# A change to a kernel

A Trainium2 kernel in raw Bass. Each change is traced through the code before it is run; then its result is given, and at the end why.

## The inputs

The reference program's inputs, by name, type and shape:

~~~text
L0_attn_hidden_states: float32 [2, 512, 256]
L0_attn_Wq: float32 [256, 256]
L0_attn_Wk: float32 [256, 256]
L0_attn_Wv: float32 [256, 256]
L0_attn_Wo: float32 [256, 256]
L0_attn_o_norm_w: float32 [16]
L0_ffn_gate_w: float32 [256, 8]
L0_ffn_w_gate: float32 [8, 256, 176]
L0_ffn_w_up: float32 [8, 256, 176]
L0_ffn_w_down: float32 [8, 176, 256]
L0_ffn_sw_gate: float32 [256, 352]
L0_ffn_sw_up: float32 [256, 352]
L0_ffn_sw_down: float32 [352, 256]
L1_attn_Wl: float32 [256, 320]
L1_attn_bl: float32 [320]
L1_attn_Wr: float32 [256, 320]
L1_attn_br: float32 [320]
L1_attn_conv_w: float32 [4, 1, 320]
L1_attn_conv_b: float32 [320]
L1_attn_Wa: float32 [320, 320]
L1_attn_ba: float32 [320]
L1_attn_Wi: float32 [320, 320]
L1_attn_bi: float32 [320]
L1_attn_lam: float32 [320]
L1_attn_Wo: float32 [320, 256]
L1_attn_bo: float32 [256]
L1_ffn_select_weight: float32 [8, 256, 8]
L1_ffn_select_mean_diff: float32 [8, 256]
L1_ffn_imp_center: float32 [8]
L1_ffn_imp_slope: float32 [8]
L1_ffn_lora_update: float32 [8, 256, 8]
L1_ffn_lora_degen: float32 [8, 256, 8]
L1_ffn_bias_w: float32 [8, 256]
L1_ffn_debias_w: float32 [8, 256]
~~~

## The kernel

This version passes the check below. Parts that the changes do not touch are left out, as marked.

~~~python
from contextlib import ExitStack
import numpy as np
import concourse.bass as bass
from concourse import mybir
ALU = mybir.AluOpType
ACT = mybir.ActivationFunctionType
AX = mybir.AxisListType
F32 = mybir.dt.float32
F32R = mybir.dt.float32r
BF16 = mybir.dt.bfloat16
P = 128
B, S, D = 2, 512, 256
T = B * S // P
TB = S // P
KD = D // P
LN_EPS = 1e-5
NEG = -1e30
H, DH, BLK, TOPK = 16, 16, 32, 4
# ... lines 19 to 26 left out
CH = ECH + SCH
EROW = E + 8 - EK
HALVES = 2
STEPS = HALVES * CH
# ... lines 31 to 35 left out
SLOTS = 4
HID = 320
HT = -(-HID // P)
# ... lines 39 to 54 left out
PREP_SLOT = [0, 8]
# ... lines 56 to 58 left out
A_SLOT = 16
PASS_SLOTS = B * NG * LOADS // 2
MAX_SLOTS = [A_SLOT + PASS_SLOTS // B, A_SLOT + PASS_SLOTS]
B_SLOT = A_SLOT + PASS_SLOTS
SUM_SLOT = [[B_SLOT + (w * LOADS + r) // 2 + 1 for r in LAST_LOAD] for w in range(B * NG)]
# ... lines 64 to 69 stand in the diff
def spread(ap, axis, n):
    v = ap.unsqueeze(axis)
    shape = list(v.shape)
    shape[axis] = n
# ... lines 74 to 81 left out
    def sem(self, name):
        return self.ctx.enter_context(self.nc.semaphore(name))
def chain(eng, sem):
    done = [0]
    def link(ins):
        done[0] += 1
        ins.then_inc(sem, 1)
        eng.wait_ge(sem, done[0])
    return link
def split_matmul(pe, out, l_hi, l_lo, r_hi, r_lo, start, stop, skip=False):
    pe.matmul(out, l_hi, r_hi, start=start, stop=False, skip_group_check=skip)
    pe.matmul(out, l_hi, r_lo, start=False, stop=False, skip_group_check=skip)
    return pe.matmul(out, l_lo, r_hi, start=False, stop=stop, skip_group_check=skip)
def layer0(nc, a, x1, cst):
    ctx = ExitStack()
    with ctx:
# ... lines 98 to 103 left out
        x = xn = x1
        xh = m.sb("xh", [P, KD, T * P], F32R)
        xl = m.sb("xl", [P, KD, T * P], F32R)
# ... lines 107 to 109 left out
        KS = m.sb("KS", [P, H, T * P], BF16)
# ... lines 111 to 120 left out
        wr = m.sb("wr", [P, 2, 3, 256])
        wh = m.sb("wh", [P, 3, 3, 256], F32R)
# ... lines 123 to 156 left out
        gb = m.sb("gb", [P, 512])
        gh = m.sb("gh", [P, 2, 512], F32R)
# ... lines 159 to 166 left out
        wo_h = m.sb("wo_h", [P, KD, D], F32R)
        wo_l = m.sb("wo_l", [P, KD, D], F32R)
        bank = [m.ps(f"bank{i}") for i in range(8)]
        bank_b = [bank[i][:, :].bitcast(BF16) for i in range(8)]
        parts_dram = nc.dram_tensor("parts_dram", (B, 2, 3, D, S), BF16, kind="Internal").ap()
        bias_dram = nc.dram_tensor("bias_dram", (B, D, S), BF16, kind="Internal").ap()
        max_dram = nc.dram_tensor("max_dram", (B, 3 * H, S), BF16, kind="Internal").ap()
        x_in = [m.sem(f"x_in{b}") for b in range(B)]
        sem_wp, sem_wo, sem_const, x_again = (m.sem(n) for n in ("wp_in", "wo_in", "const_in", "x_again"))
# ... lines 176 to 178 left out
        xT_ready, xh_ready, xl_ready = m.sem("xT_ready"), m.sem("xh_ready"), m.sem("xl_ready")
# ... lines 180 to 193 left out
        w_in = [m.sem("w_in0"), m.sem("w_in1")]
        wh_ready, wl_ready = m.sem("wh_ready"), m.sem("wl_ready")
        G_ready, U_ready, th_ready, G_read, g_ready, gh_ready, gl_ready, down_done = (
            m.sem(n) for n in ("G_ready", "U_ready", "th_ready", "G_read", "g_ready", "gh_ready", "gl_ready",
                               "down_done"))
        y_read = m.sem("y_read")
        A_ready, A_read, max_ready, maxT_ready, maxT_read, max_out = (
            m.sem(n) for n in ("A_ready", "A_read", "max_ready", "maxT_ready", "maxT_read", "max_out"))
        B_ready, P_ready, PV_done, oT_ready, oTT_ready, ob_ready = (
# ... lines 203 to 209 stand in the diff
        def unit_of(u):
            return u // (NG * TB), (u // TB) % NG, u % TB
        xr = KS[:, 4:12, 0:S].bitcast(F32)
        yth = QS[:, 0:8, 0:S].bitcast(F32)
# ... lines 214 to 216 left out
        def _(sp):
# ... lines 218 to 268 left out
            sp.dma_start(xr, a["x"].rearrange("(t p) d -> p t d", p=P)).then_inc(x_again, 16)
        @block.gpsimd
        def _(pool):
# ... lines 272 to 279 left out
            for b in range(B):
                tb = slice(b * TB, (b + 1) * TB)
# ... lines 282 to 284 left out
            pool.tensor_tensor(wp_l[:, :, :], wp[:, :, :], wp_h[:, :, :].bitcast(F32), ALU.subtract).then_inc(wpl_ready, 1)
            def split_chunk(s):
                pool.wait_ge(wh_ready, s + 1)
                if s >= 3:
                    pool.wait_ge(down_done, s - 2)
                pool.tensor_tensor(wl[:, s % 3, :, :], wr[:, s % 2, :, :], wh[:, s % 3, :, :].bitcast(F32),
                                   ALU.subtract).then_inc(wl_ready, 1)
            def inverse_roots(w):
                pool.wait_ge(rms_in, w + 1)
                pool.tensor_tensor(small[:, 2, :, :], small[:, 1, :, :],
# ... lines 295 to 310 stand in the diff
                pool.tensor_tensor(qkr[:, t, :], rot_a[:, t % 2, :], rot_b[:, t % 2, :],
                                   ALU.add).then_inc(rope_ready, 1)
            for s in range(STEPS):
                if s + 1 < STEPS:
                    split_chunk(s + 1)
                slot(s * SLOTS)
                slot(s * SLOTS + 1)
                pool.wait_ge(gh_ready, s + 1)
                if s >= 2:
                    pool.wait_ge(down_done, s - 1)
                pool.tensor_tensor(gl[:, s % 2, :], gb[:, :], gh[:, s % 2, :].bitcast(F32),
                                   ALU.subtract).then_inc(gl_ready, 1)
                if s == WO_STEP:
                    pool.wait_ge(woh_ready, 1)
                    pool.tensor_tensor(wo_l[:, :, :], wo[:, :, :], wo_h[:, :, :].bitcast(F32),
# ... lines 326 to 335 stand in the diff
                if s >= 2:
                    act.wait_ge(wh_ready, s - 1)
                    act.wait_ge(wl_ready, s - 1)
                act.dma_start(wr[:, s % 2, :, :], a["w_chunks"][s % CH]).then_inc(w_in[s % 2], 16)
# ... lines 340 to 342 left out
            act.copy(wp_h[:, :, :], wp[:, :, :]).then_inc(wph_ready, 1)
            for n in range(2 * B):
                b, c = n // 2, n % 2
                act.wait_ge(xT_ready, n + 1)
                act.copy(xh[:, c, b * S:(b + 1) * S], bank[n][:, :]).then_inc(xh_ready, 1)
            def values(t):
# ... lines 349 to 351 left out
                act.copy(V[:, t, :, 0:DH], vg[:, 0:D].rearrange("p (h d) -> p h d", d=DH))
                act.copy(lg[:, t, :], vg[:, D:D + E]).then_inc(vg_read, 1)
            def split_chunk(s):
                act.wait_ge(w_in[s % 2], 16 * (s // 2 + 1))
                if s >= 3:
                    act.wait_ge(down_done, s - 2)
                act.copy(wh[:, s % 3, :, :], wr[:, s % 2, :, :]).then_inc(wh_ready, 1)
            def bias_rows(b):
# ... lines 360 to 362 left out
                act.copy(biasT[:, :, :].rearrange("p f t -> p (f t)"), bank_b[2][:, :]).then_inc(biasT_read, 1)
# ... lines 364 to 367 left out
            act.activation(rt[:, 1, :, :], rt[:, 0, :, :], ACT.Exp).then_inc(e_out, 1)
            def half_silu(n):
                act.wait_ge(PV_done, NG * TB)
                act.wait_ge(y_read, 2 * (n + 1))
                act.activation(yth[:, n * TB:(n + 1) * TB, :], y[:, n * TB:(n + 1) * TB, :], ACT.Tanh,
                               scale=0.5).then_inc(yth_ready, 1)
            def slot(q):
                for b in range(B):
                    if PREP_SLOT[b] <= q < PREP_SLOT[b] + 4:
                        k = q - PREP_SLOT[b]
                        n = 4 * b + k
                        act.wait_ge(qkT_ready, n + 1)
                        if b:
                            act.wait_ge(gate_ready, 1)
                            act.wait_ge(kmb_ready, 2)
                            act.wait_ge(R1_ready, 4)
                        act.copy(X[:, k, :], bank[n % 2][:, :]).then_inc(X_ready, 1)
                        if n >= 4:
# ... lines 386 to 391 stand in the diff
                        bias_rows(b)
                    if q == MAX_SLOTS[b] + 1:
                        act.wait_ge(maxT_ready, b + 1)
                        act.copy(msT[:, b, :], bank_b[2][0:48, 0:512]).then_inc(maxT_read, 1)
                if not B_SLOT <= q < B_SLOT + PASS_SLOTS:
                    return
                if q == B_SLOT:
                    act.wait_ge(wol_ready, 1)
                for k in (2 * (q - B_SLOT), 2 * (q - B_SLOT) + 1):
                    j, heads = exp_loads(0)[k % LOADS]
                    n = (S - j * P) * len(heads)
                    act.wait_ge(B_ready, k + 1)
                    if k >= 8:
                        act.wait_ge(PV_done, (k - 8) // LOADS * TB + exp_loads(0)[(k - 8) % LOADS][0] + 1)
                    act.activation(PT[:, k % 8, 0:n], bank[k % 2][:, 0:n], ACT.Exp,
                                   scale=float(DH) ** -0.5).then_inc(P_ready, 1)
            for s in range(STEPS):
                act.wait_ge(G_ready, s + 1)
                if s >= 1:
                    act.wait_ge(G_read, s)
                act.activation(th[:, :], bank[3][:, :], ACT.Tanh, scale=0.5).then_inc(th_ready, 1)
                if s == 0:
# ... lines 414 to 428 stand in the diff
                    act.wait_ge(sem_wo, 16)
                    act.copy(wo_h[:, :, :], wo[:, :, :]).then_inc(woh_ready, 1)
                if s == YTH_STEP:
                    half_silu(0)
            for q in range(STEPS * SLOTS, SLOT_END):
                slot(q)
            half_silu(1)
            for n in range(2 * B):
                act.wait_ge(onT_ready, n + 1)
                act.copy(xh[:, n % 2, (n // 2) * S:(n // 2 + 1) * S], bank[n][:, :]).then_inc(onh_ready, 1)
        @block.vector
        def _(dve):
            link = chain(dve, dve_step)
            for b in range(B):
# ... lines 443 to 449 left out
                tb = slice(b * TB, (b + 1) * TB)
                dve.tensor_scalar(ve[:, tb], mv[:, tb, 1], LN_EPS, None, ALU.add).then_inc(var_ready, 1)
            for b in range(B):
                dve.wait_ge(rstd_ready, b + 1)
                for t in range(b * TB, (b + 1) * TB):
                    dve.tensor_scalar(xn[:, t, :], x[:, t, :], mv[:, t, 0:1], rstd[:, t:t + 1],
                                      ALU.subtract, ALU.mult).then_inc(xn_ready, 1)
            for n in range(2 * B):
                b, c = n // 2, n % 2
                dve.wait_ge(xh_ready, n + 1)
                dve.tensor_tensor(xl[:, c, b * S:(b + 1) * S], bank[n][:, :],
                                  xh[:, c, b * S:(b + 1) * S].bitcast(F32), ALU.subtract).then_inc(xl_ready, 1)
# ... lines 462 to 475 left out
            def key_means_and_rest(b, k):
# ... lines 477 to 483 left out
                dve.tensor_tensor(R1[:, n % 2, :], X[:, k, :], parts[n % 4][:, 0, :],
                                  ALU.subtract).then_inc(R1_ready, 1)
# ... lines 486 to 492 left out
            def gates_in(b):
                for i in range(1, TB):
# ... lines 495 to 499 left out
                    dve.tensor_tensor(gates[:, i - 1, :, 0:NBLK],
                                      bank[(i - 1) // 2][:, o:o + H * NBLK].rearrange("p (h n) -> p h n", n=NBLK),
                                      spread(gate_add[:, i, :], 1, H), ALU.add).then_inc(gate_read, 1)
# ... lines 503 to 517 left out
            def router_in():
                dve.wait_ge(vg_read, T)
                link(dve.tensor_reduce(rm[:, 0, :], lg[:, :, :], AX.X, ALU.max))
                dve.tensor_tensor(rt[:, 0, :, :], lg[:, :, :], spread(rm[:, 0, :], 2, E), ALU.subtract).then_inc(e_in, 1)
            def router_out():
# ... lines 523 to 538 left out
                dve.tensor_tensor(cs[:, :, 2 * E:3 * E], rt[:, 3, :, :], cs[:, :, E:2 * E],
                                  ALU.subtract).then_inc(comb_ready, 1)
# ... lines 541 to 548 left out
            def maxima_parts(b):
# ... lines 550 to 555 left out
                dve.tensor_tensor(ms[:, tb, 2, :], mr[:, 1, :, :], ms[:, tb, 1, :],
                                  ALU.subtract).then_inc(max_ready, 1)
# ... lines 558 to 590 left out
            def slot(q):
                for b in range(B):
                    if PREP_SLOT[b] <= q < PREP_SLOT[b] + 4:
                        key_means_and_rest(b, q - PREP_SLOT[b])
                    if q == GATE_SLOT[b]:
                        gates_in(b)
                    for i in range(1, TB):
                        if q == SELECT_SLOTS[b][i - 1]:
                            if i == 1:
                                select(b * TB)
                            select(b * TB + i)
                if A_SLOT <= q < A_SLOT + PASS_SLOTS:
                    for k in (2 * (q - A_SLOT), 2 * (q - A_SLOT) + 1):
                        head_maxima(k)
                for b in range(B):
                    if q + 1 == MAX_SLOTS[b]:
                        maxima_parts(b)
                for w in range(B * NG):
                    if q == SUM_SLOT[w][-1]:
                        out_rows(w)
                if out_unit(q, 0) is not None:
                    out_tokens(out_unit(q, 0))
                if out_unit(q, 2) is not None:
                    rms_sums(out_unit(q, 2))
                if out_unit(q, 4) is not None:
                    rms_scale(out_unit(q, 4))
            def take_y(n):
                dve.wait_ge(down_done, (n + 1) * CH)
                for k in range(2):
                    dve.tensor_copy(y[:, n * TB + 2 * k:n * TB + 2 * k + 2, :],
                                    bank[6 + k][:, :].rearrange("p (t d) -> p t d", d=D)).then_inc(y_read, 1)
            def silu_y(n):
                dve.wait_ge(yth_ready, n + 1)
                half = y[:, n * TB:(n + 1) * TB, :]
                link(dve.scalar_tensor_tensor(out=half, in0=yth[:, n * TB:(n + 1) * TB, :], scalar=1.0, in1=half,
                                              op0=ALU.add, op1=ALU.mult))
# ... lines 627 to 630 left out
            for s in range(STEPS):
                c = s % CH
                dve.wait_ge(th_ready, s + 1)
                if s >= 1:
                    dve.wait_ge(g_ready, s)
                dve.scalar_tensor_tensor(out=s2[:, :], in0=th[:, :], scalar=1.0, in1=bank[3][:, :],
                                         op0=ALU.add, op1=ALU.mult).then_inc(G_read, 1)
                slot(s * SLOTS)
                dve.wait_ge(U_ready, s + 1)
                dve.wait_ge(G_read, s + 1)
                if s >= 1:
                    dve.wait_ge(gh_ready, s)
                    dve.wait_ge(gl_ready, s)
                if c < ECH:
                    link(dve.scalar_tensor_tensor(out=uv[:, :], in0=s2[:, :], scalar=0.5, in1=bank[4][:, :],
                                                  op0=ALU.mult, op1=ALU.mult))
                    dve.tensor_tensor(gb[:, :], uv[:, :], bank[5][:, :], ALU.mult).then_inc(g_ready, 1)
# ... lines 648 to 653 stand in the diff
                    take_y(0)
                if s == YTH_STEP + 1:
                    silu_y(0)
            take_y(1)
            for q in range(STEPS * SLOTS, SLOT_END):
                slot(q)
            if OUT_SLOT[-1] + 2 >= max(SLOT_END, STEPS * SLOTS):
                rms_sums(B * NG - 1)
            if OUT_SLOT[-1] + 4 >= max(SLOT_END, STEPS * SLOTS):
                rms_scale(B * NG - 1)
            for n in range(2 * B):
                dve.wait_ge(onh_ready, n + 1)
# ... lines 666 to 679 stand in the diff
            for n in range(2 * B):
                b, c = n // 2, n % 2
                for i in range(TB):
                    pe.wait_ge(xn_ready, b * TB + i + 1)
# ... lines 684 to 687 left out
            def project(t):
                pe.wait_ge(xl_ready, 2 * (t // TB + 1))
# ... lines 690 to 692 left out
                for c in range(KD):
                    ins = split_matmul(pe, bank[4 + t % 2][:, :], xh[:, c, tokens(t)], xl[:, c, tokens(t)],
                                       wp_h[:, c, 0:512], wp_l[:, c, 0:512], c == 0, c == KD - 1)
                ins.then_inc(qk_ready, 1)
                for c in range(KD):
                    ins = split_matmul(pe, bank[6 + t % 2][:, 0:264], xh[:, c, tokens(t)], xl[:, c, tokens(t)],
                                       wp_h[:, c, 512:776], wp_l[:, c, 512:776], c == 0, c == KD - 1)
# ... lines 700 to 739 left out
            pe.wait_ge(xl_ready, 2 * B)
# ... lines 741 to 799 left out
            def transpose_out(q):
                pe.wait_ge(oT_ready, q + 1)
                pe.wait_ge(g_ready, min(OUT_SLOT[q] // SLOTS + 1, STEPS))
# ... lines 803 to 805 left out
            def gate_product(s):
                part = slice(s // CH * S, (s // CH + 1) * S)
# ... lines 808 to 815 left out
            def up_product(s):
                n, c = s // CH, s % CH
                part = slice(n * S, (n + 1) * S)
                w = s % 3
                if s >= 1:
                    pe.wait_ge(g_ready, s)
# ... lines 822 to 824 left out
                if c < ECH:
                    if any(q < s * SLOTS for q in OUT_SLOT):
                        pe.wait_ge(ob_ready, sum(q < s * SLOTS for q in OUT_SLOT))
                    ins = pe.matmul(bank[5][:, :], ksel[:, c, :], combT[:, part], start=True, stop=True)
                ins.then_inc(U_ready, 1)
            def down(s, k):
# ... lines 831 to 838 left out
                if k:
                    ins.then_inc(down_done, 1)
            def slot(q):
                for b in range(B):
                    if PREP_SLOT[b] <= q < PREP_SLOT[b] + 4:
                        transpose_qk(b, q - PREP_SLOT[b])
                    if q == GATE_SLOT[b]:
                        block_gates(b)
                    if q == BIAS_SLOT[b]:
                        transpose_bias(b)
                if A_SLOT <= q < A_SLOT + PASS_SLOTS:
                    for k in (2 * (q - A_SLOT), 2 * (q - A_SLOT) + 1):
                        scores_by_query(k)
                for b in range(B):
                    if q == MAX_SLOTS[b] + 1:
                        transpose_maxima(b)
                if B_SLOT <= q < B_SLOT + PASS_SLOTS:
                    for k in (2 * (q - B_SLOT), 2 * (q - B_SLOT) + 1):
                        scores_by_key(k)
                for w in range(B * NG):
                    for j in range(TB):
                        if q == SUM_SLOT[w][j]:
                            values_sum(w * TB + j)
                if out_unit(q, 0) is not None:
                    transpose_out(out_unit(q, 0))
            for s in range(STEPS):
                gate_product(s)
                slot(s * SLOTS)
# ... lines 867 to 869 left out
                slot(s * SLOTS + 1)
                if s >= 1:
                    down(s - 1, 0)
                slot(s * SLOTS + 2)
                if s >= 1:
                    down(s - 1, 1)
                slot(s * SLOTS + 3)
            down(STEPS - 1, 0)
            down(STEPS - 1, 1)
            for q in range(STEPS * SLOTS, SLOT_END):
                slot(q)
            for n in range(2 * B):
                b, c = n // 2, n % 2
                pe.wait_ge(on_ready, (b + 1) * NG)
                for i in range(TB):
                    ins = pe.transpose(bank[n][:, i * P:(i + 1) * P], xn[:, b * TB + i, c * P:(c + 1) * P], ident[:, :])
# ... lines 886 to 898 stand in the diff
    with ctx:
        m = Mem(nc, ctx)
        ident = cst["ident"]
        w_lr_h = m.sb("w_lr_h", [P, KD, 2 * HP], F32R)
        w_lr_l = m.sb("w_lr_l", [P, KD, 2 * HP], F32R)
        w_ai_h = m.sb("w_ai_h", [P, HT, 2 * HP], F32R)
        w_ai_l = m.sb("w_ai_l", [P, HT, 2 * HP], F32R)
        w_o_h = m.sb("w_o_h", [P, HT, D], F32R)
        w_o_l = m.sb("w_o_l", [P, HT, D], F32R)
        w_f = m.sb("w_f", [P, KD, FW])
        md = m.sb("md", [P, KD, 2 * N_SEL])
        w_g = m.sb("w_g", [OW, D])
        vec = m.sb("vec", [P, 10, HT])
        vec2 = m.sb("vec2", [P, 10, HT])
        sel_vec = m.sb("sel_vec", [P, 3, N_SEL])
        bo = m.sb("bo", [P, D])
# ... lines 915 to 921 left out
        xn = m.sb("xn1", [P, T, D])
        xsq = m.sb("xsq", [P, D])
        nsq = m.sb("nsq", [P, T])
        xh = m.sb("xh1", [P, KD, T * P], F32R)
        xl = m.sb("xl1", [P, KD, T * P], F32R)
        xT = m.sb("xT1", [P, KD, T * P])
# ... lines 928 to 940 left out
        w_o = acts[:, 2, 0:HT * D].rearrange("p (k n) -> p k n", n=D)
# ... lines 942 to 950 left out
        ed = m.sb("ed", [P, T, D])
        eth = xT[:, :, :].rearrange("p k n -> p (k n)").rearrange("p (t d) -> p t d", d=D)
        o1 = [left[:, b, 0:2, :].rearrange("p a (i d) -> p (a i) d", d=D) for b in range(B)]
        bank = [m.ps(f"lbank{i}") for i in range(8)]
        sems = {}
        def sem(name):
            if name not in sems:
                sems[name] = m.sem("l1_" + name)
            return sems[name]
        w_in = {n: m.sem("in_" + n) for n in ("lr", "ai", "o", "f", "vec", "selc")}
        var_ready, rstd_ready, xn_ready, nsq_ready = (sem(n) for n in ("var", "rstd", "xn", "nsq"))
        xT_ready, xh_ready, xl_ready = sem("xT"), sem("xh"), sem("xl")
        wh_ready, wl_ready = sem("wh"), sem("wl")
        R_ready, rin_ready, u_ready, uh_ready, ul_ready = (
            sem(n) for n in ("R", "rin", "u", "uh", "ul"))
        vec_ready, vec_exp, vec_dve, vec_ln, half_done = (sem(n) for n in ("vecr", "vexp", "vdve", "vln", "half"))
# ... lines 967 to 969 left out
            sem(n) for n in ("L", "left", "prod", "ph", "pl", "O"))
        F_ready, F_read, fc_ready, fcm_ready, fb_ready, fb_read = (
            sem(n) for n in ("F", "Fread", "fc", "fcm", "fb", "fbread"))
# ... lines 973 to 978 stand in the diff
            return slice(t * P, (t + 1) * P)
        block = ctx.enter_context(nc.Block())
        @block.sync
        def _(sp):
            def load(dst, src, s):
                sp.dma_start(dst, src).then_inc(w_in[s], 16)
# ... lines 985 to 989 left out
            load(vec[:, :, :], a["vecs"], "vec")
# ... lines 991 to 996 left out
            load(bo[:, :], a["L1_attn_bo"].unsqueeze(0).broadcast_to([P, D]), "selc")
# ... lines 998 to 1003 left out
        def _(pool):
# ... lines 1005 to 1007 left out
            for b in range(B):
                tb = slice(b * TB, (b + 1) * TB)
                pool.wait_ge(var_ready, b + 1)
                pool.tensor_tensor(rstd[:, tb], ve[:, tb], mhalf[:, tb], ALU.pow).then_inc(rstd_ready, 1)
            for k, (lo, raw, hi) in enumerate(((w_lr_l, w_lr, w_lr_h), (w_ai_l, w_ai, w_ai_h), (w_o_l, w_o, w_o_h))):
                pool.wait_ge(wh_ready, k + 1)
                pool.tensor_tensor(lo[:, :, :], raw, hi[:, :, :].bitcast(F32), ALU.subtract).then_inc(wl_ready, 1)
            def rests_of_u(b):
                for p in range(HT):
                    n = b * HT + p
                    pool.wait_ge(uh_ready, n + 1)
                    pool.tensor_tensor(ul[:, b, p, :], u[:, b, p, :], uh[:, b, p, :].bitcast(F32),
                                       ALU.subtract).then_inc(ul_ready, 1)
            def rests_of_products(b):
                for p in range(HT):
# ... lines 1023 to 1025 left out
                    pool.tensor_tensor(pl[:, p, :], drv[:, p, :], ph[:, p, :].bitcast(F32),
                                       ALU.subtract).then_inc(pl_ready, 1)
# ... lines 1028 to 1031 left out
            for t in range(T):
                pool.wait_ge(gated_ready, t + 1)
                pool.tensor_tensor(o1[t // TB][:, t % TB, :], xn[:, t, :], x1[:, t, :], ALU.add).then_inc(out_ready, 1)
        @block.scalar
        def _(act):
# ... lines 1037 to 1046 stand in the diff
                act.copy(xh[:, c, b * S:(b + 1) * S], bank[n][:, :]).then_inc(xh_ready, 1)
            act.wait_ge(half_done, 2)
            def convolution_in(b):
                for p in range(HT):
# ... lines 1051 to 1054 left out
                    act.activation(rin[:, n % 2, TAPS - 1:], bank[4 + p][:, :], ACT.Identity,
                                   bias=vec[:, 1, p:p + 1]).then_inc(rin_ready, 1)
                    act.wait_ge(rin_ready, n + 1)
                    act.activation(cv[:, n % 2, :], rin[:, n % 2, 0:S], ACT.Identity, scale=vec[:, 6, p:p + 1],
                                   bias=vec[:, 2, p:p + 1]).then_inc(tap_ready, 1)
            def split_u(b):
                for p in range(HT):
                    act.wait_ge(u_ready, b * HT + p + 1)
                    act.copy(uh[:, b, p, :], u[:, b, p, :]).then_inc(uh_ready, 1)
            def left_gelu(b):
                for p in range(HT):
                    act.wait_ge(L_ready, b * HT + p + 1)
                    act.activation(left[:, b, p, :], bank[p][:, :], ACT.Gelu_apprx_tanh,
                                   bias=vec[:, 0, p:p + 1]).then_inc(left_ready, 1)
            def decays(b):
                act.wait_ge(vec_ready, 1)
# ... lines 1071 to 1073 left out
                for p in range(HT):
                    n = b * HT + p
                    act.wait_ge(A_ready, n + 1)
                    act.activation(ta[:, p, :], bank[p][:, :], ACT.Tanh, scale=0.5,
                                   bias=vec2[:, 4, p:p + 1]).then_inc(ta_ready, 1)
                    act.wait_ge(ta_ready, n + 1)
                    act.activation(sqd[:, p, :], ta[:, p, :], ACT.Exp, scale=vec2[:, 7, p:p + 1],
                                   bias=vec2[:, 7, p:p + 1]).then_inc(sqd_ready, 1)
                    act.activation(dec[:, p, :], ta[:, p, :], ACT.Exp, scale=vec2[:, 6, p:p + 1],
                                   bias=vec2[:, 6, p:p + 1]).then_inc(dec_ready, 1)
                for p in range(HT):
                    act.wait_ge(om_ready, b * HT + p + 1)
                    act.activation(sqd[:, p, :], sqd[:, p, :], ACT.Sqrt, scale=-1.0).then_inc(beta_ready, 1)
                for p in range(HT):
                    act.wait_ge(I_ready, b * HT + p + 1)
                    act.activation(ti[:, p, :], bank[3 + p][:, :], ACT.Tanh, scale=0.5,
                                   bias=vec2[:, 5, p:p + 1]).then_inc(ti_ready, 1)
            def split_products(b):
                for p in range(HT):
                    act.wait_ge(prod_ready, b * HT + p + 1)
                    if b:
                        act.wait_ge(O_ready, 1)
                    act.copy(ph[:, p, :], drv[:, p, :]).then_inc(ph_ready, 1)
            def transposed_selection():
                for n in range(2):
                    act.wait_ge(ZT_ready, n + 1)
                    act.copy(ZT[:, n * 512:(n + 1) * 512], bank[6 + n][0:OW, :]).then_inc(ZT_read, 1)
            convolution_in(0)
# ... lines 1102 to 1107 stand in the diff
                    act.wait_ge(nsq_ready, t)
                act.activation(xsq[:, :], xn[:, t, :], ACT.Square, accum_out=nsq[:, t:t + 1]).then_inc(nsq_ready, 1)
            act.wait_ge(w_in["o"], 16)
            act.copy(w_o_h[:, :, :], w_o).then_inc(wh_ready, 1)
# ... lines 1112 to 1117 stand in the diff
            decays(0)
            transposed_selection()
            split_products(0)
            for t in range(T):
                act.wait_ge(ed_ready, t + 1)
                act.activation(eth[:, t, :], ed[:, t, :], ACT.Tanh, scale=0.5).then_inc(eth_ready, 1)
# ... lines 1124 to 1126 left out
        def _(dve):
            link = chain(dve, dve_step)
            for b in range(B):
                for t in range(b * TB, (b + 1) * TB):
                    ins = dve.bn_stats(st[:, t, :], x1[:, t, :])
# ... lines 1132 to 1135 left out
                tb = slice(b * TB, (b + 1) * TB)
                dve.tensor_scalar(ve[:, tb], mv[:, tb, 1], LN_EPS, None, ALU.add).then_inc(var_ready, 1)
            for b in range(B):
                dve.wait_ge(rstd_ready, b + 1)
# ... lines 1140 to 1170 stand in the diff
                r, c = rin[:, n % 2, :], cv[:, n % 2, :]
                for k in (1, 2):
                    link(dve.scalar_tensor_tensor(out=c, in0=r[:, k:S + k], scalar=vec[:, 6 + k, p:p + 1],
                                                  in1=c, op0=ALU.mult, op1=ALU.add))
                dve.scalar_tensor_tensor(out=u[:, b, p, :], in0=r[:, 3:S + 3], scalar=vec[:, 9, p:p + 1],
                                         in1=c, op0=ALU.mult, op1=ALU.add).then_inc(u_ready, 1)
            def edit_in():
# ... lines 1178 to 1188 left out
                link(dve.tensor_tensor(f1[:, :, :], Y[:, :, 0:NS], spread(fb[:, 0:NS], 1, T), ALU.subtract))
                link(dve.tensor_tensor(f1[:, :, :], f1[:, :, :], f1[:, :, :], ALU.mult))
                link(dve.tensor_reduce(z[:, 0, :, :].rearrange("p t n -> p (t n)"),
                                       f1[:, :, :].rearrange("p t (n s) -> p (t n) s", s=S_SEL), AX.X, ALU.add))
                link(dve.scalar_tensor_tensor(out=z[:, 1, :, :], in0=Y[:, :, 2 * NS:FW], scalar=-2.0,
                                              in1=spread(fb[:, 2 * NS:FW], 1, T), op0=ALU.mult, op1=ALU.add))
                link(dve.tensor_tensor(z[:, 1, :, :], z[:, 1, :, :], spread(nsq[:, :], 2, N_SEL), ALU.add))
                link(dve.reciprocal(z[:, 2, :, :], z[:, 1, :, :]))
                link(dve.tensor_tensor(z[:, 0, :, :], z[:, 0, :, :], z[:, 2, :, :], ALU.mult))
                dve.wait_ge(w_in["selc"], 16 * 5)
                link(dve.tensor_tensor(z[:, 0, :, :], z[:, 0, :, :], spread(sel_vec[:, 0, :], 1, T), ALU.subtract))
                link(dve.tensor_tensor(z[:, 1, :, :], z[:, 0, :, :], spread(sel_vec[:, 1, :], 1, T), ALU.mult))
                dve.tensor_scalar(z[:, 1, :, :], z[:, 1, :, :], -88.0, None, ALU.max).then_inc(z_ready, 1)
            def edit_select():
                NS = N_SEL * S_SEL
                dve.wait_ge(ez_ready, 1)
                link(dve.tensor_scalar(z[:, 3, :, :], z[:, 2, :, :], 1.0, None, ALU.add))
# ... lines 1206 to 1217 left out
            def recurrence(b):
                for p in range(HT):
                    dve.wait_ge(sqd_ready, b * HT + p + 1)
                    dve.tensor_scalar(sqd[:, p, :], sqd[:, p, :], 1.0, -1e-12, ALU.subtract,
                                      ALU.min).then_inc(om_ready, 1)
                for p in range(HT):
                    n = b * HT + p
                    dve.wait_ge(ti_ready, n + 1)
                    link(dve.scalar_tensor_tensor(out=ti[:, p, :], in0=ti[:, p, :], scalar=1.0, in1=u[:, b, p, :],
                                                  op0=ALU.add, op1=ALU.mult))
# ... lines 1228 to 1233 left out
                    link(dve.tensor_tensor_scan(ti[:, p, :], dec[:, p, :], drv[:, p, :], 0.0, ALU.mult, ALU.add))
                    dve.wait_ge(left_ready, n + 1)
                    dve.tensor_tensor(drv[:, p, :], ti[:, p, :], left[:, b, p, :], ALU.mult).then_inc(prod_ready, 1)
            def gated_out(b):
                for k in range(2):
                    dve.wait_ge(O_ready, b + 1)
                    dve.tensor_tensor(o1[b][:, 2 * k:2 * k + 2, :], bank[6 + k][:, :].rearrange("p (t d) -> p t d", d=D),
                                      spread(bo[:, :], 1, 2), ALU.add).then_inc(o_read, 1)
                for t in range(b * TB, (b + 1) * TB):
                    dve.wait_ge(o_read, 2 * b + (t % TB) // 2 + 1)
                    dve.wait_ge(edited, t + 1)
                    dve.scalar_tensor_tensor(out=xn[:, t, :], in0=o1[b][:, t % TB, :], scalar=0.5, in1=ed[:, t, :],
                                             op0=ALU.mult, op1=ALU.mult).then_inc(gated_ready, 1)
            for p in range(HT):
                conv(0, p)
# ... lines 1249 to 1254 stand in the diff
            for t in range(T):
                dve.wait_ge(D_ready, t // 2 + 1)
                if t >= 2:
                    dve.wait_ge(ed_ready, t - 1)
                dve.tensor_tensor(ed[:, t, :], bank[6 + t // 2 % 2][:, t % 2 * D:(t % 2 + 1) * D], xn[:, t, :],
                                  ALU.subtract).then_inc(D_read, 1)
                dve.wait_ge(D_read, t + 1)
                dve.scalar_tensor_tensor(out=ed[:, t, :], in0=ed[:, t, :], scalar=zm[:, 1, t:t + 1],
                                         in1=xn[:, t, :], op0=ALU.mult, op1=ALU.add).then_inc(ed_ready, 1)
            for t in range(T):
                dve.wait_ge(eth_ready, t + 1)
                dve.scalar_tensor_tensor(out=ed[:, t, :], in0=eth[:, t, :], scalar=1.0, in1=ed[:, t, :],
                                         op0=ALU.add, op1=ALU.mult).then_inc(edited, 1)
# ... lines 1268 to 1271 left out
        def _(pe):
# ... lines 1273 to 1278 left out
            def branch_in(b, side, first_bank, done):
                for p in range(HT):
                    w = slice(side * HP + p * P, side * HP + (p + 1) * P)
# ... lines 1282 to 1285 left out
                    for k in range(KD):
                        ins = split_matmul(pe, bank[first_bank + p][:, :], w_lr_h[:, k, w], w_lr_l[:, k, w],
                                           xh[:, k, b * S:(b + 1) * S], xl[:, k, b * S:(b + 1) * S],
# ... lines 1289 to 1306 left out
            def mix_out(b):
# ... lines 1308 to 1311 left out
                for k in range(HT):
                    pe.wait_ge(pl_ready, b * HT + k + 1)
                    for i in range(TB):
                        ins = split_matmul(pe, bank[6 + i // 2][:, i % 2 * D:(i % 2 + 1) * D],
                                           ph[:, k, tokens(i)], pl[:, k, tokens(i)], w_o_h[:, k, :], w_o_l[:, k, :],
                                           k == 0 and i % 2 == 0, k == HT - 1, skip=True)
                ins.then_inc(O_ready, 1)
            def edit_products():
                pe.wait_ge(w_in["f"], 64)
                for k in range(KD):
                    ins = pe.matmul(bank[7][0:2 * N_SEL, 0:FW], md[:, k, :], w_f[:, k, :],
                                    start=(k == 0), stop=(k == KD - 1))
# ... lines 1324 to 1327 left out
                for t in range(T):
                    if t >= 2:
                        pe.wait_ge(F_read, t - 1)
                    for k in range(KD):
                        ins = pe.matmul(bank[3 + t % 2 * 4][:, 0:FW], xT[:, k, tokens(t)], w_f[:, k, :],
                                        start=(k == 0), stop=(k == KD - 1))
                    ins.then_inc(F_ready, 1)
            def edit_update():
# ... lines 1336 to 1340 left out
                pe.wait_ge(w_in["selc"], 16 * 5)
                pe.wait_ge(ZT_read, 2)
                for n in range(TB):
                    if n >= 2:
                        pe.wait_ge(D_read, 2 * (n - 1))
                    for t in (2 * n, 2 * n + 1):
                        ins = pe.matmul(bank[6 + n % 2][:, t % 2 * D:(t % 2 + 1) * D], ZT[:, tokens(t)], w_g[:, :],
                                        start=True, stop=True)
                    ins.then_inc(D_ready, 1)
# ... lines 1350 to 1356 stand in the diff
            branch_in(1, 0, 0, L_ready)
            gates(0)
            edit_update()
# ... lines 1360 to 1438 left out
def program(nc, a, out):
    with ExitStack() as ctx:
        m = Mem(nc, ctx)
        x1 = m.sb("x1", [P, T, D])
# ... lines 1443 to 1464 left out
~~~

## The check

Each version is built for the chip and then run in the instruction-level simulator with its race detector on. The run must end, and the outputs must be finite and agree with the reference within bounds. A version can fail by a data race, a semaphore race, a deadlock, NaN or inf, wrong values, a read of memory that it has not written, or a refusal by the build. The simulator fills memory that was never written with NaN and refuses most reads of bytes that still belong to an earlier tile.

## Change 1, to the kernel above

~~~diff
--- before.py
+++ after.py
@@ -64,6 +64,7 @@
 OUT_SLOT = [next(q for q in range(v[-1] + 1, v[-1] + 4) if q % SLOTS >= 2) for v in SUM_SLOT]
 SLOT_END = OUT_SLOT[-1] + 1
 WO_STEP = 6
+DVE_STEP = B_SLOT // SLOTS
 YTH_STEP = (B_SLOT + PASS_SLOTS // 2) // SLOTS + 2
 def out_unit(q, lag):
     return OUT_SLOT.index(q - lag) if q - lag in OUT_SLOT else None
@@ -203,7 +204,7 @@
             m.sem(n) for n in ("B_ready", "P_ready", "PV_done", "oT_ready", "oTT_ready", "ob_ready"))
         rms_in, rms_out, on_ready, onT_ready, onh_ready, onl_ready = (
             m.sem(n) for n in ("rms_in", "rms_out", "on_ready", "onT_ready", "onh_ready", "onl_ready"))
-        yth_ready, s_ready, x1_ready = m.sem("yth_ready"), m.sem("s_ready"), m.sem("x1_ready")
+        yth_ready, s_ready, gated_ready = m.sem("yth_ready"), m.sem("s_ready"), m.sem("gated_ready")
         dve_step, act_step, pool_step = m.sem("dve_step"), m.sem("act_step"), m.sem("pool_step")
         def tokens(t, n=1):
             return slice(t * P, (t + n) * P)
@@ -295,16 +296,14 @@
                                    mhalf[:, 0:TB * HG].rearrange("p (i h) -> p i h", h=HG), ALU.pow).then_inc(rms_out, 1)
             def slot(q):
                 for b in range(B):
-                    if PREP_SLOT[b] <= q < PREP_SLOT[b] + 4:
-                        n = 4 * b + q - PREP_SLOT[b]
+                    if PREP_SLOT[b] < q <= PREP_SLOT[b] + 4:
+                        n = 4 * b + q - PREP_SLOT[b] - 1
                         pool.wait_ge(M_ready, n + 1)
                         pool.wait_ge(R1_ready, n + 1)
                         if n >= 4:
                             pool.wait_ge(parts_out[n % 4], 16)
                         pool.tensor_tensor(parts[n % 4][:, 2, :], R1[:, n % 2, :], parts[n % 4][:, 1, :],
                                            ALU.subtract).then_inc(L_ready, 1)
-                if out_unit(q, 3) is not None:
-                    inverse_roots(out_unit(q, 3))
             split_chunk(0)
             for t in range(T):
                 pool.wait_ge(qk_read, t + 1)
@@ -326,10 +325,17 @@
                                        ALU.subtract).then_inc(wol_ready, 1)
                 slot(s * SLOTS + 2)
                 slot(s * SLOTS + 3)
-            for q in range(STEPS * SLOTS, SLOT_END):
-                slot(q)
-            if OUT_SLOT[-1] + 3 >= max(SLOT_END, STEPS * SLOTS):
+                for q in range(s * SLOTS, (s + 1) * SLOTS):
+                    if out_unit(q, 3) is not None:
+                        inverse_roots(out_unit(q, 3))
+            if OUT_SLOT[-1] + 3 >= STEPS * SLOTS:
                 inverse_roots(B * NG - 1)
+            pool.wait_ge(x_again, 16)
+            pool.wait_ge(onT_ready, 2 * B)
+            for n in range(T // 2):
+                pair = slice(2 * n, 2 * n + 2)
+                pool.wait_ge(gated_ready, n + 1)
+                pool.tensor_tensor(x1[:, pair, :], xr[:, pair, :], y[:, pair, :], ALU.add)
         @block.scalar
         def _(act):
             def load_chunk(s):
@@ -386,6 +392,8 @@
                             act.wait_ge(parts_out[n % 4], 16)
                         act.wait_ge(X_ready, n + 1)
                         act.copy(parts[n % 4][:, 0, :], X[:, k, :]).then_inc(H_ready, 1)
+                    if PREP_SLOT[b] < q <= PREP_SLOT[b] + 4:
+                        n = 4 * b + q - PREP_SLOT[b] - 1
                         act.wait_ge(R1_ready, n + 1)
                         act.copy(parts[n % 4][:, 1, :], R1[:, n % 2, :]).then_inc(M_ready, 1)
                     if q == BIAS_SLOT[b]:
@@ -414,15 +422,16 @@
                     act.wait_ge(combT_ready, 1)
                     act.copy(combT[:, :], bank_b[6][0:64, :]).then_inc(combT_read, 1)
                 slot(s * SLOTS)
-                if s + 1 < STEPS:
+                if s < DVE_STEP:
                     split_chunk(s + 1)
                 if s + 2 < STEPS:
                     load_chunk(s + 2)
                 slot(s * SLOTS + 1)
-                act.wait_ge(g_ready, s + 1)
-                if s >= 2:
-                    act.wait_ge(down_done, s - 1)
-                act.copy(gh[:, s % 2, :], gb[:, :]).then_inc(gh_ready, 1)
+                if s < DVE_STEP:
+                    act.wait_ge(g_ready, s + 1)
+                    if s >= 2:
+                        act.wait_ge(down_done, s - 1)
+                    act.copy(gh[:, s % 2, :], gb[:, :]).then_inc(gh_ready, 1)
                 slot(s * SLOTS + 2)
                 slot(s * SLOTS + 3)
                 if s == WO_STEP:
@@ -648,6 +657,13 @@
                 else:
                     dve.scalar_tensor_tensor(out=gb[:, :], in0=s2[:, :], scalar=0.5, in1=bank[4][:, :],
                                              op0=ALU.mult, op1=ALU.mult).then_inc(g_ready, 1)
+                if s >= DVE_STEP:
+                    dve.wait_ge(g_ready, s + 1)
+                    dve.wait_ge(down_done, s - 1)
+                    dve.tensor_copy(gh[:, s % 2, :], gb[:, :]).then_inc(gh_ready, 1)
+                    if s + 1 < STEPS:
+                        dve.wait_ge(w_in[(s + 1) % 2], 16 * ((s + 1) // 2 + 1))
+                        dve.tensor_copy(wh[:, (s + 1) % 3, :, :], wr[:, (s + 1) % 2, :, :]).then_inc(wh_ready, 1)
                 for q in range(s * SLOTS + 1, (s + 1) * SLOTS):
                     slot(q)
                 if s == CH:
@@ -666,14 +682,12 @@
                 part = (slice(None), n % 2, slice((n // 2) * S, (n // 2 + 1) * S))
                 dve.tensor_tensor(xl[part], bank[n][:, :], xh[part].bitcast(F32), ALU.subtract).then_inc(onl_ready, 1)
             silu_y(1)
-            for t in range(T):
-                dve.wait_ge(s_ready, t + 1)
-                link(dve.scalar_tensor_tensor(out=y[:, t, :], in0=y[:, t, :], scalar=0.5,
-                                              in1=bank[4 + t % 2][:, 0:D], op0=ALU.mult, op1=ALU.mult))
-                if t == 0:
-                    dve.wait_ge(x_again, 16)
-                    dve.wait_ge(onT_ready, 2 * B)
-                dve.tensor_tensor(x1[:, t, :], xr[:, t, :], y[:, t, :], ALU.add).then_inc(x1_ready, 1)
+            for n in range(T // 2):
+                pair = slice(2 * n, 2 * n + 2)
+                dve.wait_ge(s_ready, n + 1)
+                dve.scalar_tensor_tensor(out=y[:, pair, :], in0=y[:, pair, :], scalar=0.5,
+                                         in1=bank[4 + n % 2][:, :].rearrange("p (t d) -> p t d", d=D),
+                                         op0=ALU.mult, op1=ALU.mult).then_inc(gated_ready, 1)
         @block.tensor
         def _(pe):
             pe.wait_ge(cst["ident_in"], 16)
@@ -886,13 +900,15 @@
                 ins.then_inc(onT_ready, 1)
             pe.wait_ge(woh_ready, 1)
             pe.wait_ge(wol_ready, 1)
-            for t in range(T):
-                pe.wait_ge(onl_ready, 2 * (t // TB + 1))
-                if t >= 2:
-                    pe.wait_ge(x1_ready, t - 1)
-                for c in range(KD):
-                    ins = split_matmul(pe, bank[4 + t % 2][:, 0:D], xh[:, c, tokens(t)], xl[:, c, tokens(t)],
-                                       wo_h[:, c, :], wo_l[:, c, :], c == 0, c == KD - 1)
+            for n in range(T // 2):
+                pe.wait_ge(onl_ready, 2 * (2 * n // TB + 1))
+                if n >= 2:
+                    pe.wait_ge(gated_ready, n - 1)
+                for t in (2 * n, 2 * n + 1):
+                    for c in range(KD):
+                        ins = split_matmul(pe, bank[4 + n % 2][:, t % 2 * D:(t % 2 + 1) * D],
+                                           xh[:, c, tokens(t)], xl[:, c, tokens(t)],
+                                           wo_h[:, c, :], wo_l[:, c, :], c == 0, c == KD - 1, skip=True)
                 ins.then_inc(s_ready, 1)
 def layer1(nc, a, x1, out, cst):
     ctx = ExitStack()
@@ -973,6 +989,7 @@
         z_ready, ez_ready, ZO_ready, ZT_ready, ZT_read, D_ready, ed_ready, eth_ready, out_ready = (
             sem(n) for n in ("z", "ez", "ZO", "ZT", "ZTread", "Dg", "ed", "eth", "out"))
         o_read, gated_ready = sem("o_read"), sem("gated")
+        xT_copied = sem("xTc")
         tap_ready, edited, D_read = sem("tap"), sem("edited"), sem("Dread")
         dve_step, act_step, pool_step, stored = sem("dve_step"), sem("act_step"), sem("pool_step"), sem("stored")
         def tokens(t):
@@ -1037,10 +1054,6 @@
             link = chain(act, act_step)
             act.wait_ge(w_in["lr"], 16)
             act.copy(w_lr_h[:, :, :], w_lr).then_inc(wh_ready, 1)
-            act.wait_ge(vec_dve, 1)
-            act.activation(vec2[:, 1, :], vec2[:, 0, :], ACT.Exp, scale=-1.0).then_inc(vec_exp, 1)
-            act.wait_ge(vec_dve, 2)
-            act.activation(vec2[:, 3, :], vec2[:, 2, :], ACT.Ln).then_inc(vec_ln, 1)
             for n in range(2 * B):
                 b, c = n // 2, n % 2
                 act.wait_ge(xT_ready, n + 1)
@@ -1102,6 +1115,8 @@
             act.wait_ge(w_in["ai"], 16)
             act.copy(w_ai_h[:, :, :], w_ai).then_inc(wh_ready, 1)
             split_u(0)
+            act.wait_ge(vec_dve, 1)
+            act.activation(vec2[:, 1, :], vec2[:, 0, :], ACT.Exp, scale=-1.0).then_inc(vec_exp, 1)
             for t in range(T):
                 act.wait_ge(xn_ready, t + 1)
                 if t:
@@ -1112,6 +1127,8 @@
             left_gelu(0)
             convolution_in(1)
             left_gelu(1)
+            act.wait_ge(vec_dve, 2)
+            act.activation(vec2[:, 3, :], vec2[:, 2, :], ACT.Ln).then_inc(vec_ln, 1)
             split_u(1)
             act.wait_ge(z_ready, 1)
             act.activation(z[:, 2, :, :], z[:, 1, :, :], ACT.Exp, scale=-1.0).then_inc(ez_ready, 1)
@@ -1140,31 +1157,34 @@
                 for t in range(b * TB, (b + 1) * TB):
                     dve.tensor_scalar(xn[:, t, :], x1[:, t, :], mv[:, t, 0:1], rstd[:, t:t + 1],
                                       ALU.subtract, ALU.mult).then_inc(xn_ready, 1)
-            dve.wait_ge(w_in["vec"], 16)
-            link(dve.tensor_scalar(vec2[:, 8, :], vec[:, 5, :], -1.0, None, ALU.mult))
-            dve.tensor_tensor(vec2[:, 0, :], vec[:, 5, :], vec2[:, 8, :], ALU.max).then_inc(vec_dve, 1)
-            dve.wait_ge(vec_exp, 1)
-            dve.tensor_scalar(vec2[:, 2, :], vec2[:, 1, :], 1.0, None, ALU.add).then_inc(vec_dve, 1)
-            dve.wait_ge(vec_dve, 2)
-            link(dve.tensor_scalar(vec2[:, 6, :], vec2[:, 2, :], 1.0, None, ALU.subtract))
-            link(dve.tensor_scalar(vec2[:, 7, :], vec2[:, 6, :], 0.0, None, ALU.is_equal))
-            link(dve.tensor_tensor(vec2[:, 6, :], vec2[:, 6, :], vec2[:, 7, :], ALU.add))
-            link(dve.reciprocal(vec2[:, 6, :], vec2[:, 6, :]))
-            dve.wait_ge(vec_ln, 1)
-            link(dve.tensor_tensor(vec2[:, 6, :], vec2[:, 6, :], vec2[:, 3, :], ALU.mult))
-            link(dve.tensor_tensor(vec2[:, 6, :], vec2[:, 6, :], vec2[:, 7, :], ALU.add))
-            link(dve.tensor_tensor(vec2[:, 6, :], vec2[:, 6, :], vec2[:, 1, :], ALU.mult))
-            link(dve.scalar_tensor_tensor(out=vec2[:, 8, :], in0=vec2[:, 8, :], scalar=0.0, in1=vec2[:, 6, :],
-                                          op0=ALU.max, op1=ALU.add))
-            dve.tensor_scalar(vec2[:, 6, :], vec2[:, 8, :], -4.0, None, ALU.mult)
-            dve.tensor_scalar(vec2[:, 7, :], vec2[:, 8, :], -8.0, None, ALU.mult)
-            dve.tensor_scalar(vec2[:, 4:6, :], vec[:, 3:5, :], 0.5, None, ALU.mult).then_inc(vec_ready, 1)
             for n in range(2 * B):
                 b, c = n // 2, n % 2
                 part = (slice(None), c, slice(b * S, (b + 1) * S))
                 dve.wait_ge(xh_ready, n + 1)
-                dve.tensor_copy(xT[part], bank[n][:, :])
                 dve.tensor_tensor(xl[part], bank[n][:, :], xh[part].bitcast(F32), ALU.subtract).then_inc(xl_ready, 1)
+            for n in range(2 * B):
+                b, c = n // 2, n % 2
+                dve.tensor_copy(xT[:, c, b * S:(b + 1) * S], bank[n][:, :]).then_inc(xT_copied, 1)
+            dve.wait_ge(w_in["vec"], 16)
+            link(dve.tensor_scalar(vec2[:, 8, :], vec[:, 5, :], -1.0, None, ALU.mult))
+            dve.tensor_tensor(vec2[:, 0, :], vec[:, 5, :], vec2[:, 8, :], ALU.max).then_inc(vec_dve, 1)
+            def decay_constants():
+                dve.wait_ge(vec_exp, 1)
+                dve.tensor_scalar(vec2[:, 2, :], vec2[:, 1, :], 1.0, None, ALU.add).then_inc(vec_dve, 1)
+                dve.wait_ge(vec_dve, 2)
+                link(dve.tensor_scalar(vec2[:, 6, :], vec2[:, 2, :], 1.0, None, ALU.subtract))
+                link(dve.tensor_scalar(vec2[:, 7, :], vec2[:, 6, :], 0.0, None, ALU.is_equal))
+                link(dve.tensor_tensor(vec2[:, 6, :], vec2[:, 6, :], vec2[:, 7, :], ALU.add))
+                link(dve.reciprocal(vec2[:, 6, :], vec2[:, 6, :]))
+                dve.wait_ge(vec_ln, 1)
+                link(dve.tensor_tensor(vec2[:, 6, :], vec2[:, 6, :], vec2[:, 3, :], ALU.mult))
+                link(dve.tensor_tensor(vec2[:, 6, :], vec2[:, 6, :], vec2[:, 7, :], ALU.add))
+                link(dve.tensor_tensor(vec2[:, 6, :], vec2[:, 6, :], vec2[:, 1, :], ALU.mult))
+                link(dve.scalar_tensor_tensor(out=vec2[:, 8, :], in0=vec2[:, 8, :], scalar=0.0, in1=vec2[:, 6, :],
+                                              op0=ALU.max, op1=ALU.add))
+                dve.tensor_scalar(vec2[:, 6, :], vec2[:, 8, :], -4.0, None, ALU.mult)
+                dve.tensor_scalar(vec2[:, 7, :], vec2[:, 8, :], -8.0, None, ALU.mult)
+                dve.tensor_scalar(vec2[:, 4:6, :], vec[:, 3:5, :], 0.5, None, ALU.mult).then_inc(vec_ready, 1)
             def conv(b, p):
                 n = b * HT + p
                 dve.wait_ge(tap_ready, n + 1)
@@ -1249,6 +1269,7 @@
             edit_in()
             for p in range(HT):
                 conv(1, p)
+            decay_constants()
             dve.wait_ge(w_in["selc"], 16 * 5)
             edit_select()
             recurrence(0)
@@ -1350,7 +1371,7 @@
             pe.wait_ge(wl_ready, 1)
             pe.wait_ge(xl_ready, 2)
             branch_in(0, 1, 4, R_ready)
-            pe.wait_ge(xl_ready, 2 * B)
+            pe.wait_ge(xT_copied, 2 * B)
             branch_in(0, 0, 0, L_ready)
             edit_products()
             branch_in(1, 1, 4, R_ready)
~~~

### Trace

1. Hunks in diff order.
- Constants: adds `DVE_STEP = B_SLOT // SLOTS`.
- Semaphores: `x1_ready` becomes `gated_ready` in layer0.
- Pool slots: `L_ready` work moves one slot later. `inverse_roots` moves to the step's end. A tail adds `x1 = xr + y` in four pairs.
- ACT slots: the `M_ready` copy moves one slot later.
- ACT steps: the `gh` and `wh` copies stop at `DVE_STEP`, and DVE does the later ones.
- DVE and PE tail: pairs of tokens in banks 4 and 5, with `s_ready` and `gated_ready` counting to 4.
- Layer1: adds `xT_copied`. The `vec2` Exp and Ln move later on ACT, and the DVE constants go into `decay_constants()`. The `xT` copies follow all `xl` writes, and PE waits on `xT_copied`.

2. Prep shift. Does R1, two deep, deadlock DVE?
- n=0: X and H at slot 0, M(0) and L(0) at slot 1. n=3: M and L at slot 4. n=4: X at slot 8, M at slot 9. n=7: M at slot 12.
- If DVE reuses R1 at n=3 (slot 3), it needs M(1) and L(1), which sit at slot 2 of ACT and Pool. Both come after `gh` of step 0. That copy needs only `g_ready` 1, which DVE issues before its slots 1 to 3, so there is no cycle.
- `parts[n % 4][:, 1, :]` for n>=4 follows the `parts_out` wait that ACT passed at the previous slot. The guards inside `key_means_and_rest` are left out.

3. Handover of `wh`. ACT issues chunk s+1 for s < DVE_STEP, and its last is chunk DVE_STEP. DVE then writes DVE_STEP+1 onward.
- Slot reuse: chunk s+1 takes `(s + 1) % 3`, last held by chunk s-2. `dve.wait_ge(down_done, s - 1)` covers that chunk's products.
- `wr`: the load of chunk s+3 waits `wh_ready` and `wl_ready` at s+2, so it follows DVE's read and Pool's read.
- `w_in`: chunk s+1 waits 16*((s+1)//2+1). The next increment of that semaphore is that same gated load, so no other DMA can meet the wait.
- Could DVE's first `wh_ready` increment overtake ACT's last? Step s begins on `th_ready` s+1, hence on the gate product of chunk s, which consumes that `wh`. Its wait is in left-out lines.

4. Handover of `gh`. Before `gb` of step s, DVE waits `gh_ready` s, so ACT's final increment precedes DVE's first. `g_ready` s+1 orders `gb` before its copy. `down_done` s-1 frees `gh[:, s % 2]`. The next `gb` still waits `gh_ready` and `gl_ready`. This closes.

5. Does moving `inverse_roots` hang DVE?
- `OUT_SLOT` has q%4 of 2 or 3, so lag 3 falls at 1 or 2 and lag 4 at 2 or 3 of the next step.
- DVE's `rms_scale` in step s needs Pool's end of step s. Pool needs `gh_ready` s+1, `wh_ready` s+2 and `down_done` s-1, and DVE supplies or passes all of these before slots 1 to 3. `rms_sums` at slot 0 or 1 comes earlier. No cycle.
- The dropped tail loop matters only if a unit before the last has lag 3 at or beyond STEPS*SLOTS. ECH and SCH are left out, so this stays undecided.

6. Layer0 tail.
- n=0: PE waits `onl_ready` 2 and fills bank 4 columns 0:256, then 256:512. The second group's start clears bits but no data, as the Trainium skill's PSUM page states. The first group is already complete, so its sums survive.
- n=2: PE waits `gated_ready` 1, DVE's read of bank 4. n=3: it waits 2, for bank 5.
- DVE reads one PSUM operand, 512 fp32. The `y` written by `silu_y` is linked.
- Pool reads `xr`, [P, 2, 256] of SBUF, after `x_again` 16, and `y` after `gated_ready` n+1. It overwrites x1 (also xn) after `onT_ready` 4. All operands are SBUF.
- The last Pool writes carry no increment, and layer1's bn_stats reads x1. The old last DVE writes were likewise awaited by no printed line, so ordering rests on the block's end in both. No printed line decides that further.

7. Layer1 `xT`. Transposes use banks 0 to 3. After `xl_ready` 2, PE writes only banks 4 to 6 with `branch_in(0, 1, 4, R_ready)`. Banks 0 to 2, and later 3 and 7, follow `pe.wait_ge(xT_copied, 2 * B)`. DVE's copies come after `xh_ready` 4 and all `xl`. DVE's queue is FIFO, so `xT_copied` 4 also covers `xl` for b=1. This closes.

8. Layer1 cycle check. ACT's Exp waits `vec_dve` 1, which DVE issues before `conv(0, p)`. ACT's Ln waits `vec_dve` 2, issued after `edit_in` and `conv(1, p)`. The taps for `conv(1, p)` come from `convolution_in(1)`, which precedes the Ln. `left_gelu(1)` needs `branch_in(1, 0, 0, L_ready)`, placed before `gates(0)`. `edit_select` waits `ez_ready`, issued by ACT after the Ln and `split_u(1)`. No cycle.

9. Waits that left with the block removed from ACT. `act.wait_ge(vec_dve, 1)` stood before the `xh` copies. DVE raises `vec_dve` only after `dve.wait_ge(w_in["vec"], 16)`. That wait therefore also ordered the load of `vec` before every later ACT instruction.

10. Who reads `vec` on ACT now? `convolution_in(0)` runs before the moved wait and issues `bias=vec[:, 1, p:p + 1]`, then `scale=vec[:, 6, p:p + 1]` and `bias=vec[:, 2, p:p + 1]`. Does another wait cover them?
- ACT's earlier waits are `w_in["lr"]`, `xT_ready` and `half_done`. The first belongs to a different DMA. The Trainium skill's DMA page says DMAs on one engine or queue are not ordered and that the DMA's own completion semaphore must be awaited.
- Through PE: the right branch waits `xl_ready` 2 and `wl_ready` 1. DVE now increments `xl_ready` before it waits `w_in["vec"]`, so that path carries nothing about `vec`.
- Through Pool: the printed work covers roots and weight rests, with no `vec` operand. The origin of `half_done` is left out.
- Lines 1051 to 1054 are left out. They must define `n`, wait for the right product and guard the two-deep `rin`. A `vec` wait there is not shown.
- `split_u(0)` does not close it either: for p=0, ACT's bias read is upstream of the `tap_ready` that DVE awaits.

11. Consequence for p=0, b=0. The SP DMA writes `vec` while ACT reads `vec[:, 1, 0:1]`, and no printed edge joins them. Even if the small load lands early in time, the accesses stay unordered. `left_gelu(0)` comes after the new `vec_dve` wait and is covered. DVE's `conv` is covered by its own wait.

12. Weighing. The step handovers, pair banks and layer1 slot order close on printed waits. The unit before the last in `inverse_roots` depends on unseen constants. The strongest fault is the lost transitive order between the `vec` load and the first convolution activations, present on every schedule unless a left-out line waits on `w_in["vec"]`. The race detector should meet it before any value comparison. The forecast is a data race.

Verdict before the run: it fails with a data race (chance of passing: 24 in 100).

### Result

The version failed with a data race.

~~~text
RaceCondition: Single-core race (core 0)
READ(vec) without proper synchronization with prior op WRITE(vec) that updates in_vec to 16, but this READ only waited on in_vec >= 0. The prior op is SDMA packets on HWDGE queue of SP (qSPDynamicHW) engines 0,1,2,3,4,5,6,7,8,9,10,11,12,13,14,15 (#61 on engine 0).
Prior Instruction I-4278 :  SP DMACopy out=[dt.float32@vec_set:[[30, 128], [1, 30]]] in=[dt.float32@in_vecs_dram_set:[[30, 128], [1, 30]]] queue=qSPDynamicHW mode=Copy oob_is_err=True cce_op=AluOpType.bypass single_packet=False ant_dge_precooked=True  update:S[in_vec]+=16
Current Instruction I-4375 : ACT Activation wait:S[l1_R]>=1 out=[dt.float32@rin_set+3:[[1030, 128], [1, 512]]] in=[dt.float32@lbank4_set:[[512, 128], [1, 512]], dt.float32@vec_set+3:[[30, 128], [1, 1]], 1, 0] func=ActivationFunctionType.Identity  update:S[l1_rin]++1
~~~

## Trying a fix

Steps 9 to 11 found this: I-4278 is the SP load of `vec`, and I-4375 is the p=0 activation, whose `vec_set+3` is `vec[:, 1, 0:1]`. It waits only on `l1_R`. ACT needs its own `in_vec` 16 wait before `convolution_in(0)`, covering every later ACT read.

~~~diff
--- before.py
+++ after.py
@@ -1112,4 +1112,5 @@
                     act.wait_ge(ZT_ready, n + 1)
                     act.copy(ZT[:, n * 512:(n + 1) * 512], bank[6 + n][0:OW, :]).then_inc(ZT_read, 1)
+            act.wait_ge(w_in["vec"], 16)
             convolution_in(0)
             act.wait_ge(w_in["ai"], 16)
~~~

ACT now waits on the load's full count before its first read of `vec`, and its later activations follow in queue order. The load waits on nothing that ACT produces in the printed lines, and `in_vec` reaches 16 once, so neither a cycle nor a miscount is expected. DVE already waits for itself. The remaining risk is a second fault later in layer1, around `xT_copied` or `decay_constants()`, hidden by the first stop. Chance of passing: 87 in 100.

The patched version passed the check.

The patched version passed the check, so the wait closes the reported race, and the check found no later fault behind it. It was not run on a chip. The patch cures the fault. ACT still has its Exp after `split_u(0)` and its Ln after `left_gelu(1)`, so no part of the change is given up. ACT only holds `convolution_in(0)` until the load has landed. No other printed place needs the wait.

## Why change 1 failed

The deciding rule is in the Trainium skill's DMA page: only the full completion count shows that a load's data has landed.

Before the change two paths carried that order to ACT. One was `act.wait_ge(vec_dve, 1)` before the `xh` copies. The other was DVE's wait on the load, which preceded every layer1 `xl_ready` increment. A chip has the same missing order and could use a stale bias. How often the load would really be late was not run.

The trace in hindsight. Step 9 decided it by asking what the removed `vec_dve` wait had also protected, and steps 10 and 11 then reached the exact read. Step 10 rested on lines 1051 to 1054 being unseen. The message settles that doubt, since the read had waited only on `in_vec >= 0`.

Two doubts stayed open: the `inverse_roots` tail in step 5, and the unawaited last `x1` writes in step 6. The patched version keeps both pieces of code, and its simulator pass found no fault in them. Steps 2 and 10 also left the guards of `key_means_and_rest` and the origin of `half_done` unread.

To carry over. When a wait moves later or is removed, list every write that it ordered, directly or through other engines, DMA loads among them. Check that each access now ahead of it, on any engine, is still ordered after that write's completion, which for a load is its full completion count.
